# A change to a kernel

A Trainium2 kernel in raw Bass. Each change is traced through the code before it is run; then its result is given, and at the end why.

## The inputs

From the reference program:

~~~python
kernel_name = 'mk_seq_preln_d1_jaxref_r8_93ebb0'
_drawn_inputs = setup_inputs
def setup_inputs(seed: int=0):
    np.random.seed(seed)
    _w = jnp.asarray
    def _L0_attn_setup():
        import jax, jax.numpy as jnp
        import numpy as np
        from jax import lax
        N_EMBD = 128
        N_HEAD = 16
        HEAD_DIM = N_EMBD // N_HEAD
        EPS = 1e-06
        B, T = (4, 256)
        def _feature_map(x):
            return jax.nn.elu(x) + 1.0
        key = jax.random.key(seed)
        ks = jax.random.split(key, 5)
        scale = 1.0 / np.sqrt(N_EMBD)
        return {'x': jax.random.normal(ks[0], (B, T, N_EMBD), jnp.float32), 'W_attn': jax.random.normal(ks[1], (N_EMBD, 3 * N_EMBD), jnp.float32) * scale, 'b_attn': jax.random.normal(ks[2], (3 * N_EMBD,), jnp.float32) * 0.01, 'W_proj': jax.random.normal(ks[3], (N_EMBD, N_EMBD), jnp.float32) * scale, 'b_proj': jax.random.normal(ks[4], (N_EMBD,), jnp.float32) * 0.01}
    _L0_attn_in = _L0_attn_setup()
    def _L0_ffn_setup():
        import jax, jax.numpy as jnp
        import numpy as np
        B, S, D = (4, 256, 128)
        EXP = 4
        H = EXP * D
        E = 8
        TOP_K = 2
        key = jax.random.key(seed)
        ks = jax.random.split(key, 8)
        scale1 = 1.0 / np.sqrt(D)
        scale2 = 1.0 / np.sqrt(H)
        x = jax.random.normal(ks[0], (B, S, D), dtype=jnp.float32)
        W1 = jax.random.uniform(ks[1], (E, D, H), jnp.float32, -scale1, scale1)
        b1 = jax.random.uniform(ks[2], (E, H), jnp.float32, -scale1, scale1)
        W2 = jax.random.uniform(ks[3], (E, H, D), jnp.float32, -scale2, scale2)
        b2 = jax.random.uniform(ks[4], (E, D), jnp.float32, -scale2, scale2)
        Wr = jax.random.uniform(ks[5], (D, E), jnp.float32, -scale1, scale1)
        br = jax.random.uniform(ks[6], (E,), jnp.float32, -scale1, scale1)
        return {'input_emb': x, 'W1': W1, 'b1': b1, 'W2': W2, 'b2': b2, 'Wr': Wr, 'br': br}
    _L0_ffn_in = _L0_ffn_setup()
    _d = {'L0_attn_x': _L0_attn_in['x'], 'L0_attn_W_attn': _L0_attn_in['W_attn'], 'L0_attn_b_attn': _L0_attn_in['b_attn'], 'L0_attn_W_proj': _L0_attn_in['W_proj'], 'L0_attn_b_proj': _L0_attn_in['b_proj'], 'L0_ffn_W1': _L0_ffn_in['W1'], 'L0_ffn_b1': _L0_ffn_in['b1'], 'L0_ffn_W2': _L0_ffn_in['W2'], 'L0_ffn_b2': _L0_ffn_in['b2'], 'L0_ffn_Wr': _L0_ffn_in['Wr'], 'L0_ffn_br': _L0_ffn_in['br']}
    _x0 = _d['L0_attn_x']
    _d['L0_attn_x'] = jax.random.normal(jax.random.fold_in(jax.random.key(seed), 1), (16, 256, 128), dtype=_x0.dtype)
    del _x0
    return _d
def setup_inputs(seed=0):
    import zlib
    import numpy as np
    out = dict(_drawn_inputs(seed))
    spreads = {}
    factors = {'L0_attn_b_attn': 3.594, 'L0_attn_b_proj': 3.761, 'L0_ffn_b1': 3.826, 'L0_ffn_b2': 3.225}
    for name, (base, spread) in spreads.items():
        noise = np.random.default_rng([zlib.crc32(name.encode()), seed]).standard_normal(out[name].shape)
        drawn = base * np.exp(spread * noise) if base else spread * noise
        out[name] = jnp.asarray(drawn.astype(out[name].dtype))
    for name, factor in factors.items():
        out[name] = (out[name] * factor).astype(out[name].dtype)
    return out
~~~

## The kernel

This version passes the check below. Parts that the changes do not touch are left out, as marked.

~~~python
from contextlib import ExitStack
import concourse.bass as bass
from concourse import mybir
F32 = mybir.dt.float32
F16 = mybir.dt.float16
BF16 = mybir.dt.bfloat16
I32 = mybir.dt.int32
ALU = mybir.AluOpType
ACT = mybir.ActivationFunctionType
AX = mybir.AxisListType
def block_kernel(nc, x_d, wqkv_d, bqkv_d, wproj_d, bproj_d, w1_d, b1_d, w2_d, b2_d, wr_d, br_d, out_d):
    P = 128
    SEQS, T, D = x_d.shape
    NT = SEQS * T // P
    U = SEQS
    TPU = T // P
    H, DH = 16, D // 16
    E, _, HID = w1_d.shape
    HC = HID // P
    LN_EPS, DEN_EPS = 1e-5, 1e-6
    LOADS = 4
    TPL = NT // LOADS
    UPL = TPL // TPU
# ... lines 24 to 31 left out
    B_ROWS = 96
    AHEAD = 4
    TOP = 2
    GPB = 2
    SLOTS = GPB * P
# ... lines 37 to 43 stand in the diff
    G_LAST = [G_U0[g] + GROUPS[g] - 1 for g in range(NG)]
    assert sum(GROUPS) == U
    ended_by = {G_LAST[g]: g for g in range(NG)}
    in_group = [g for g in range(NG) for _ in range(GROUPS[g])]
    SCATTERS = 2 * NT
    W_CHUNK = 2
    XG = 4
# ... lines 51 to 59 stand in the diff
        def sem(name):
            return ctx.enter_context(nc.semaphore(name))
        ps = ctx.enter_context(nc.psum_tensor("ps", [P, 8, 512], F32))
        x = sb("x", [P, NT, D])
# ... lines 64 to 71 stand in the diff
        wraw = sb("wraw", [P, 2 * E * HID])
        kvt = sb("kvt", [P, RING, TPU, KVN])
        qk = sb("qk", [P, NT, 2 * D])
        v = sb("v", [P, NT, D])
        work = sb("work", [P, TPU * NPL * D])
# ... lines 77 to 83 stand in the diff
        b1s = sb("b1s", [P, E * HC])
# ... lines 85 to 87 left out
        ident = sb("ident", [P, P])
        tri = sb("tri", [P, P])
        ones = sb("ones", [P, P])
# ... lines 91 to 95 left out
        ints = sb("ints", [P, NT], I32)
        col_i = sb("col_i", [P, 1], I32)
        col = sb("col", [P, 1])
# ... lines 99 to 105 stand in the diff
        shift = sb("shift", [P, 2, NT])
# ... lines 107 to 109 left out
        xsT = sb("xsT", [P, 3, T])
# ... lines 111 to 117 stand in the diff
        prod = sb("prod", [P, TOP, max(GROUPS) * TPU, E])
        pos_f = sb("pos_f", [P, TOP, NT])
        pos_i = sb("pos_i", [P, TOP, NT], I32)
        sc = sb("sc", [P, 24])
        wm = sb("wm", [P, 2, E])
# ... lines 123 to 132 stand in the diff
        w2p = w2[:, :, :, :, :].rearrange("p e c w d -> p (e c) w d")
# ... lines 134 to 137 left out
        def places(region):
            at = [0]
            def place(n, dt=F32):
                words = n if dt in (F32, I32) else n // 2
                at[0] += words
                assert at[0] <= region.shape[1]
                piece = region[:, at[0] - words:at[0]]
# ... lines 145 to 153 stand in the diff
        pre = in_w(2 * HC * SLOTS).rearrange("p (b c n) -> p b c n", b=2, c=HC)
        hh = in_w(2 * HC * SLOTS, F16).rearrange("p (b c n) -> p b c n", b=2, c=HC)
        hl = in_w(2 * HC * SLOTS, F16).rearrange("p (b c n) -> p b c n", b=2, c=HC)
        xg_w = in_w(XG * GPB * ROW).rearrange("p (b n) -> p b n", b=XG)
        xg = xg_w.rearrange("p b (g w) -> p b g w", g=GPB)
# ... lines 159 to 164 left out
        w2_in = sem("w2_in")
# ... lines 166 to 176 stand in the diff
        shift_done = sem("shift_done")
        norm_done = sem("norm_done")
# ... lines 179 to 201 left out
        yT_out = sem("yT_out")
        proj_done = sem("proj_done")
        x2_done = sem("x2_done")
# ... lines 205 to 212 left out
        x2T_out = sem("x2T_out")
        lg_done = sem("lg_done")
        lg_out = sem("lg_out")
        picked_done = sem("picked_done")
        rank_done = sem("rank_done")
        rank_out = sem("rank_out")
# ... lines 219 to 221 left out
        diag_done = sem("diag_done")
        spread_done = sem("spread_done")
        table_done = sem("table_done")
        loaded = [sem(f"loaded{b}") for b in range(XG)]
        yid_done = sem("yid_done")
# ... lines 227 to 230 left out
        hi_done = sem("hi_done")
        lo_done = sem("lo_done")
        down_done = sem("down_done")
        y_out = sem("y_out")
        y_scattered = [sem(f"y_scattered{b}") for b in range(2)]
        y_in = [sem(f"y_in{g}") for g in range(LOADS)]
        gap_done = sem("gap_done")
        gexp_done = sem("gexp_done")
        mix_half = sem("mix_half")
# ... lines 240 to 242 left out
        def tiles(t, u):
            return t[:, u * TPU:(u + 1) * TPU]
# ... lines 245 to 248 left out
        def slots_of(g):
            first = G_U0[g] * TPU + g
            return slice(first, first + group_tiles(g) + 1)
        def turns_before(g):
            return sum(2 if n > 2 else 1 for n in GROUPS[:g])
# ... lines 254 to 256 left out
        def _(sp):
            for g in range(LOADS):
                sp.dma_start(x[:, g * TPL:(g + 1) * TPL, :], xv[:, g * TPL:(g + 1) * TPL, :]).then_inc(x_in[g], 16)
# ... lines 260 to 269 stand in the diff
            sp.dma_start(b2p[:, :, :], b2_parts).then_inc(b2_in, 16)
            sp.wait_ge(table_done, 2)
# ... lines 272 to 274 left out
            for n in range(NBLK):
# ... lines 276 to 278 left out
                if n >= XG:
                    sp.wait_ge(turn_done, n - XG + 1)
                    sp.wait_ge(yid_done, n - XG + 1)
                sp.dma_start(xg_w[:, b, :], x_rows[bass.ds(row, SLOTS), :].rearrange("(p g) w -> p (g w)", g=GPB)
                             ).then_inc(loaded[b], 16)
            for b in range(2):
                sp.wait_ge(y_scattered[b], 16 * GPB * len(range(b, NBLK, 2)))
            for g in range(LOADS):
                gt = slice(g * TPL, (g + 1) * TPL)
                sp.dma_start(yg[:, gt], yv[:, gt]).then_inc(y_in[g], 16)
            for t in range(0, NT, 2):
                sp.wait_ge(mix_done, t + 2)
                sp.dma_start(ov[:, t:t + 2, :], x[:, t:t + 2, :]).then_inc(out_done, 16)
            sp.wait_ge(out_done, 16 * (NT // 2))
        @block.gpsimd
        def _(pool):
            nc.gpsimd.memset(ident[:], 0.0).then_inc(pchain, 1)
            nc.gpsimd.memset(ones[:], 1.0).then_inc(pchain, 1)
            nc.gpsimd.memset(neghalf[:], -0.5).then_inc(const_done, 1)
            nc.gpsimd.memset(neg1[:], -1.0).then_inc(const_done, 1)
# ... lines 299 to 305 stand in the diff
            nc.gpsimd.affine_select(out=tri[:], in_=ones[:], compare_op=ALU.is_ge, fill=0.0, base=0,
# ... lines 307 to 319 stand in the diff
            nc.gpsimd.iota(ints[:, 0:E], [[1, E]], base=0, channel_multiplier=0).then_inc(late_done, 1)
            nc.gpsimd.iota(col_i[:], [[0, 1]], base=0, channel_multiplier=1).then_inc(late_done, 1)
            pool.wait_ge(late_done, 5)
# ... lines 323 to 328 left out
            nc.gpsimd.tensor_scalar(iota8[:], iota[:], float(-E), None, ALU.add).then_inc(late_done, 1)
            nc.gpsimd.tensor_scalar(base_h[:, :, :], iota[0:1, :].unsqueeze(1).broadcast_to([1, max(GROUPS) * TPU, E]),
                                    float(REGION), None, ALU.mult).then_inc(late_done, 1)
# ... lines 332 to 343 stand in the diff
                if u >= RING:
# ... lines 345 to 360 left out
            def layer_norm_2(g):
                gt = tiles_of(g)
                pool.wait_ge(stats2_done, g + 1)
                nc.gpsimd.tensor_tensor(rstd[:, 1, gt], lnt[:, 4, gt], neghalf[:, gt], ALU.pow).then_inc(rstd2_done, 1)
                pool.wait_ge(rstd2_done, g + 1)
                nc.gpsimd.tensor_tensor(shift[:, 1, gt], lnt[:, 3, gt], rstd[:, 1, gt], ALU.mult).then_inc(shift2_done, 1)
            def scatter_x(n):
# ... lines 368 to 370 left out
                pool.wait_ge(xl_done, t // TPU + 1)
# ... lines 372 to 384 stand in the diff
                if s + 2 < U:
                    kv_products(s + 2)
                if s >= 1:
# ... lines 388 to 410 stand in the diff
                                                 ).then_inc(y_scattered[n % 2], 16)
            for n in range(NBLK):
# ... lines 413 to 424 stand in the diff
                act.wait_ge(shift_done, u // UPL + 1)
                if u >= AHEAD:
                    act.wait_ge(xT_done, u - AHEAD + 1)
                for a in range(TPU):
                    t = u * TPU + a
                    ins = nc.scalar.activation(xn1[:, u % AHEAD, a], x[:, t], ACT.Identity, bias=shift[:, 0, t:t + 1],
                                               scale=rstd[:, 0, t:t + 1])
                ins.then_inc(norm_done, 1)
            def features(u):
# ... lines 434 to 437 left out
                nc.scalar.activation(e_s[:, par].rearrange("p t d -> p (t d)"), ps[:, 2 + par, :], ACT.Exp, bias=neg1[:, :]
# ... lines 439 to 445 stand in the diff
                features(u)
                if u + AHEAD < U:
# ... lines 448 to 459 left out
            def copy_yT(u):
                act.wait_ge(yT_done, u + 1)
                if u >= 2:
                    act.wait_ge(proj_done, u - 1)
                nc.scalar.activation(xT_s[:, u % 2, :], ps[:, 6, 0:T], ACT.Copy).then_inc(yT_out, 1)
            def copy_x2(u):
                act.wait_ge(proj_done, u + 1)
                nc.scalar.activation(tiles(x, u), ps[:, 7, 0:T].rearrange("p (a d) -> p a d", a=TPU), ACT.Copy).then_inc(x2_done, 1)
            def norm_2(g):
                act.wait_ge(shift2_done, g + 1)
                for i in range(GROUPS[g]):
                    u = G_U0[g] + i
                    if u >= 4:
                        act.wait_ge(xl_done, u - 3)
                        act.wait_ge(x2T_done, turns_before(in_group[u - 4] + 1))
                    for a in range(TPU):
                        t = u * TPU + a
                        ins = nc.scalar.activation(xs[:, u % 4, a], x[:, t], ACT.Identity, bias=shift[:, 1, t:t + 1],
                                                   scale=rstd[:, 1, t:t + 1])
                    ins.then_inc(xs_done, 1)
                    act.wait_ge(xs_done, u + 1)
                    nc.scalar.activation(tiles(rows_h, u)[:, :, 0:D], xs[:, u % 4], ACT.Copy).then_inc(xh_done, 1)
            def copy_x2T(g):
                n = min(GROUPS[g], 2) * T
                act.wait_ge(x2T_done, turns_before(g) + 1)
                if g >= 1:
                    act.wait_ge(lg_done, g)
                nc.scalar.activation(xsT[:, 0:2, :].rearrange("p u t -> p (u t)")[:, 0:n], ps[:, 6, 0:n], ACT.Copy).then_inc(x2T_out, 1)
                if GROUPS[g] > 2:
                    act.wait_ge(x2T_done, turns_before(g) + 2)
                    nc.scalar.activation(xsT[:, 2, :], ps[:, 7, 0:T], ACT.Copy).then_inc(x2T_out, 1)
            def copy_logits(g):
                act.wait_ge(lg_done, g + 1)
                nc.scalar.activation(lg[:, tiles_of(g), :], ps[:, 7, 0:group_tiles(g) * E].rearrange("p (t e) -> p t e", e=E),
# ... lines 494 to 515 stand in the diff
                act.wait_ge(turn_done, n + 1)
# ... lines 517 to 523 left out
                nc.scalar.activation(hh[:, n % 2], pre[:, n % 2], ACT.Relu).then_inc(hi_done, 1)
            def copy_y(n):
                act.wait_ge(down_done, n + 1)
                if n >= XG:
                    act.wait_ge(y_scattered[n % 2], 16 * GPB * ((n - XG) // 2 + 1))
                nc.scalar.activation(ysb[:, n % XG], ps[:, 6 + n % 2, 0:GPB * D].rearrange("p (g d) -> p g d", g=GPB),
                                     ACT.Copy).then_inc(y_out, 1)
            copy_turned(0)
            copy_turned(1)
# ... lines 533 to 542 left out
        def _(dve):
            count = {"chain": 0}
            def link(ins):
                count["chain"] += 1
                ins.then_inc(chain, 1)
                dve.wait_ge(chain, count["chain"])
            def moments(t0, t1, sign):
# ... lines 550 to 554 left out
                link(nc.vector.scalar_tensor_tensor(out=l[5], in0=l[1], scalar=0.25, in1=l[1], op0=ALU.mult, op1=ALU.mult))
                nc.vector.tensor_scalar(l[3], l[0], 0.5 * sign, None, ALU.mult)
# ... lines 557 to 568 stand in the diff
                nc.vector.tensor_copy(out[0:1], twice(bias_high[0:1, cols])).then_inc(bias_done, 1)
                nc.vector.tensor_copy(out[32:33], twice(bias_mid[32:33, cols])).then_inc(bias_done, 1)
                nc.vector.tensor_tensor(out[64:65], twice(bias_rest[64:65, cols]), twice(bias_mid[64:65, cols]),
# ... lines 572 to 578 stand in the diff
            def group_moments(g):
                dve.wait_ge(bn_done, (g + 1) * TPL)
# ... lines 581 to 676 left out
            def moments_2(g):
                gt = tiles_of(g)
                dve.wait_ge(bn2_done, gt.stop)
                moments(gt.start, gt.stop, -1.0)
                variance(gt.start, gt.stop, 1.0 / X_SCALE ** 2).then_inc(stats2_done, 1)
            def split_low(g):
                for u in range(G_U0[g], G_LAST[g] + 1):
                    dve.wait_ge(xh_done, u + 1)
                    nc.vector.tensor_tensor(tiles(rows_h, u)[:, :, D:2 * D], xs[:, u % 4], tiles(rows_h, u)[:, :, 0:D],
                                            ALU.subtract).then_inc(xl_done, 1)
            def choose(g):
                gt = tiles_of(g)
# ... lines 689 to 706 stand in the diff
                    nc.vector.tensor_reduce(picked[:, mine.stop, :], picked[:, mine, :].rearrange("p t e -> p e t"), AX.X,
                                            ALU.add).then_inc(picked_done, 1)
            def positions(g):
                gt = tiles_of(g)
                n = group_tiles(g)
                dve.wait_ge(rank_done, g + 1)
                rank = ps[:, 7, T:T + n * E].rearrange("p (t e) -> p t e", e=E)
                ins = nc.vector.tensor_tensor(prod[:, :, 0:n, :], hot[:, :, gt, :], rank.unsqueeze(1).broadcast_to([P, TOP, n, E]),
                                              ALU.mult)
                ins.then_inc(rank_out, 1)
# ... lines 717 to 749 stand in the diff
                link(nc.vector.tensor_copy(cnt8[:, 1], ps[:, 6, 0:E]))
                link(nc.vector.tensor_scalar(cnt_i[:, :], cnt8[:, 1], float(SLOTS - 1), None, ALU.add))
# ... lines 752 to 764 left out
                link(nc.vector.scalar_tensor_tensor(out=t1[:, 7:8], in0=t1[:, 1:2], scalar=float(REGION), in1=t1[:, 6:7],
                                                    op0=ALU.mult, op1=ALU.add))
                nc.vector.tensor_scalar(t1[:, 8:9], t1[:, 1:2], float(E - 1), None, ALU.min).then_inc(chain, 1)
# ... lines 768 to 779 stand in the diff
            dve.wait_ge(gexp_done, 1)
            link(nc.vector.tensor_scalar(r1[:, 2, :], r1[:, 4, :], 1.0, None, ALU.add))
# ... lines 782 to 797 left out
            def hidden_low(n):
# ... lines 799 to 801 left out
                nc.vector.scalar_tensor_tensor(out=hl[:, n % 2], in0=pre[:, n % 2], scalar=0.0, in1=hh[:, n % 2],
                                               op0=ALU.max, op1=ALU.subtract).then_inc(lo_done, 1)
            def y_rows_of(n):
# ... lines 805 to 812 stand in the diff
            hidden_pre(0)
            for n in range(NBLK):
# ... lines 815 to 819 left out
            def mix(t):
# ... lines 821 to 825 left out
                nc.vector.scalar_tensor_tensor(out=xt, in0=yg[:, t, 1], scalar=r1[:, 7, t:t + 1], in1=xt,
                                               op0=ALU.mult, op1=ALU.add).then_inc(mix_done, 1)
            for t in range(NT):
# ... lines 829 to 835 stand in the diff
                    pe.wait_ge(xT_out, u - 1)
                for a in range(TPU):
                    ins = nc.tensor.transpose(ps[:, u % 2, a * P:(a + 1) * P], xn1[:, u % AHEAD, a], ident[:, :])
                ins.then_inc(xT_done, 1)
# ... lines 840 to 846 stand in the diff
                if u >= 2:
# ... lines 848 to 853 left out
                for a in range(TPU):
# ... lines 855 to 857 left out
                    ins = nc.tensor.matmul(ps[:, 4 + par, a * D:(a + 1) * D], xT, wqkv[:, 2 * D:3 * D],
# ... lines 859 to 884 left out
            def turn_y(u):
# ... lines 886 to 888 left out
                for a in range(TPU):
                    ins = nc.tensor.transpose(ps[:, 6, a * P:(a + 1) * P], y_s[:, u % 2, a], ident[:, :])
                ins.then_inc(yT_done, 1)
            def proj(u):
# ... lines 893 to 900 stand in the diff
                                           start=False, stop=(a == TPU - 1))
                ins.then_inc(proj_done, 1)
            def turn_x2(g, bank, first, n, spaced):
                for i in range(n):
                    u = first + i
                    pe.wait_ge(xs_done, u + 1)
                    for a in range(TPU):
# ... lines 908 to 942 stand in the diff
                nc.tensor.matmul(o, before_h[:, :], flat(picked[:, mine.start + 1:mine.stop, :]), start=False, stop=False)
                for i in range(n):
                    tail = picked[:, mine.start + i, :].unsqueeze(1).broadcast_to([P, n - i, E])
                    ins = nc.tensor.matmul(ps[:, 7, T + i * E:T + n * E].rearrange("p (t e) -> p t e", e=E), ones_h[:, :], tail,
                                           start=False, stop=(i == n - 1))
                ins.then_inc(rank_done, 1)
            pe.wait_ge(xT_out, U)
            pe.wait_ge(phi_done, U)
# ... lines 951 to 983 stand in the diff
            pe.wait_ge(table_done, 2)
# ... lines 985 to 1065 left out
~~~

## The check

Each version is built for the chip and then run in the instruction-level simulator with its race detector on. The run must end, and the outputs must be finite and agree with the reference within bounds. A version can fail by a data race, a semaphore race, a deadlock, NaN or inf, wrong values, a read of memory that it has not written, or a refusal by the build. The simulator fills memory that was never written with NaN and refuses most reads of bytes that still belong to an earlier tile. The race detector takes semaphore waits and drains, with what follows from them, as order. Queue order serves between TensorE's matmuls and transposes, except in the row-tile case below; on another engine it does not order a compute instruction's write after an earlier compute instruction's read, whatever the distance. It also counts as data races, when nothing orders them, two engines on one PSUM bank and 32-partition quadrant, reads included; two matmuls from different row tiles of one tiling mode into one bank and quadrant; and two Pool instructions in which different Q7 cores both read or both write the same 16 partitions, the cores being counted from each operand's start partition. A wait on an engine's compute instruction covers its earlier compute instructions. Most reads of SBUF or PSUM bytes last written under another tensor's name are refused, padding included.

## Change 1, to the kernel above

~~~diff
--- before.py
+++ after.py
@@ -37,7 +37,7 @@
     NBLK = TOP * NT // GPB + E - 1
     REGION = NT * P
     ROW = D + 2
-    TRASH = TOP * NT * P
+    YROWS = TOP * NT * P
     GROUPS = [3, 3, 3, 2, 2, 2, 1]
     NG = len(GROUPS)
     G_U0 = [sum(GROUPS[:g]) for g in range(NG)]
@@ -51,9 +51,9 @@
     xv = x_d.rearrange("s (a p) d -> p (s a) d", p=P)
     ov = out_d.rearrange("s (a p) d -> p (s a) d", p=P)
     x_rows = nc.dram_tensor("x_rows", [E * REGION + SLOTS, ROW], F32).ap()
-    y_rows = nc.dram_tensor("y_rows", [TRASH + SLOTS + 1, D], F32).ap()
+    y_rows = nc.dram_tensor("y_rows", [YROWS + NBLK * SLOTS + 1, D], F32).ap()
     b2_parts = nc.dram_tensor("b2_parts", [3, E, D], BF16).ap()
-    yv = y_rows[0:TRASH, :].rearrange("(p t c) d -> p t c d", p=P, c=TOP)
+    yv = y_rows[0:YROWS, :].rearrange("(p t c) d -> p t c d", p=P, c=TOP)
     with ExitStack() as ctx:
         def sb(name, shape, dt=F32):
             return ctx.enter_context(nc.sbuf_tensor(name, shape, dt))
@@ -64,8 +64,8 @@
         wqkv = sb("wqkv", [P, 3 * D])
         wproj = sb("wproj", [P, D])
         wr = sb("wr", [P, E])
-        br = sb("br", [1, E])
-        br_s = sb("br_s", [1, E])
+        br = sb("br", [P, E])
+        br_s = sb("br_s", [P, E])
         w1h = sb("w1h", [P, E, HID], F16)
         w1l = sb("w1l", [P, E, HID], F16)
         w2 = sb("w2", [P, E, HC, 2, D], F16)
@@ -77,7 +77,7 @@
         rows = sb("rows", [P, NT, ROW])
         bias_qk = sb("bias_qk", [B_ROWS, TPU, 2 * D], BF16)
         bias_v = sb("bias_v", [B_ROWS, TPU, D], BF16)
-        bias_p = sb("bias_p", [B_ROWS, TPU, D], BF16)
+        bproj = sb("bproj", [P, D])
         ones_b = sb("ones_b", [B_ROWS, P], BF16)
         b1r = sb("b1r", [E * HC, P])
         b1T = sb("b1T", [P, E * HC])
@@ -99,7 +99,13 @@
         iota = sb("iota", [P, E])
         iota8 = sb("iota8", [P, E])
         base_h = sb("base_h", [1, max(GROUPS) * TPU, E], F16)
-        trash = sb("trash", [P, GPB, ROW])
+        empty = sb("empty", [P, GPB, ROW])
+        slot_i = sb("slot_i", [P, NBLK, GPB], I32)
+        slot_f = sb("slot_f", [P, GPB])
+        spare = sb("spare", [P, NBLK, GPB])
+        aside = sb("aside", [P, NBLK, GPB])
+        outside = sb("outside", [P, 2, NBLK, GPB])
+        ytok = sb("ytok", [P, 2, GPB])
         st = sb("st", [P, NT, 6])
         lnt = sb("lnt", [P, 7, NT])
         rstd = sb("rstd", [P, 2, NT])
@@ -111,7 +117,7 @@
         nd = sb("nd", [P, 2, TPU, NPL * H])
         rd = sb("rd", [P, 2, TPU, H])
         lg = sb("lg", [P, NT, E])
-        r8 = sb("r8", [P, 3, NT, E])
+        r8 = sb("r8", [P, 3, max(GROUPS) * TPU, E])
         hot = sb("hot", [P, TOP, NT, E])
         r1 = sb("r1", [P, 8, NT])
         picked = sb("picked", [P, NT + NG + 1, E], F16)
@@ -123,10 +129,10 @@
         cnt8 = sb("cnt8", [P, 2, E])
         cnt_i = sb("cnt_i", [P, E], I32)
         t8 = sb("t8", [P, 4, 2, E])
-        t1 = sb("t1", [P, 12])
-        diag = sb("diag", [P, 3, NBLK])
+        t1 = sb("t1", [P, 16])
+        diag = sb("diag", [P, 5, NBLK])
         table_i = sb("table_i", [P, 2, NBLK], I32)
-        table_f = sb("table_f", [P, NBLK])
+        table_f = sb("table_f", [P, 3, NBLK])
         yid = sb("yid", [P, XG, GPB], I32)
         wf = wraw[:, :].rearrange("p (w n) -> p w n", w=2)
         wf2 = wf[:, 1].rearrange("p (n d) -> p n d", d=D)
@@ -145,9 +151,9 @@
                 return piece if dt == F32 else piece.bitcast(dt)
             return place
         in_xs = places(xs[0:B_ROWS].rearrange("p b t d -> p (b t d)"))
-        bias_in, bias_rest = in_xs(4 * D), in_xs(4 * D)
+        bias_in, bias_rest = in_xs(3 * D), in_xs(3 * D)
         in_xsT = places(xsT[0:B_ROWS].rearrange("p b t -> p (b t)"))
-        bias_high, bias_mid = in_xsT(4 * D, BF16), in_xsT(4 * D, BF16)
+        bias_high, bias_mid = in_xsT(3 * D, BF16), in_xsT(3 * D, BF16)
         in_hot = places(hot[0:E].rearrange("p c t e -> p (c t e)"))
         b2r, b2s, b2f = in_hot(D), in_hot(D), in_hot(D)
         in_w = places(wraw[:, :])
@@ -166,11 +172,12 @@
         small_in = [sem(f"small_in{g}") for g in range(7)]
         const_done = sem("const_done")
         late_done = sem("late_done")
-        trash_done = sem("trash_done")
-        trash_out = sem("trash_out")
+        empty_done = sem("empty_done")
+        empty_out = sem("empty_out")
         pchain = sem("pchain")
         chain = sem("chain")
         bias_done = sem("bias_done")
+        xb_done = sem("xb_done")
         bn_done = sem("bn_done")
         stats_done = sem("stats_done")
         rstd_done = sem("rstd_done")
@@ -260,10 +267,10 @@
             sp.dma_start(wf[:, 0, :].rearrange("p (e h) -> p e h", e=E), w1_d.rearrange("e d h -> d e h")).then_inc(w1_in, 16)
             sp.dma_start(wf[:, 1, :].rearrange("p (e c d) -> p e c d", e=E, c=HC),
                          w2_d.rearrange("e (c p) d -> p e c d", p=P)).then_inc(w2_in, 16)
-            sp.wait_ge(trash_done, 4)
+            sp.wait_ge(empty_done, 1)
             for e in range(E + 1):
                 sp.dma_start(x_rows[e * REGION:e * REGION + SLOTS, :].rearrange("(p g) w -> p g w", g=GPB),
-                             trash[:, :, :]).then_inc(trash_out, 16)
+                             empty[:, :, :]).then_inc(empty_out, 16)
             sp.wait_ge(b2_done, 1)
             sp.dma_start(b2_parts.rearrange("r e d -> e r d"), b2hml[:, :, :]).then_inc(b2_in, 16)
             sp.wait_ge(b2_in, 16)
@@ -299,7 +306,6 @@
             nc.gpsimd.memset(ones_b[:], 1.0).then_inc(const_done, 1)
             nc.gpsimd.memset(bias_qk[:], 0.0).then_inc(const_done, 1)
             nc.gpsimd.memset(bias_v[:], 0.0).then_inc(const_done, 1)
-            nc.gpsimd.memset(bias_p[:], 0.0).then_inc(const_done, 1)
             pool.wait_ge(pchain, 2)
             nc.gpsimd.affine_select(out=ident[:], in_=ident[:], compare_op=ALU.not_equal, fill=1.0, base=0,
                                     pattern=[[-1, P]], channel_multiplier=1).then_inc(const_done, 1)
@@ -307,13 +313,14 @@
                                     pattern=[[1, P]], channel_multiplier=-1).then_inc(const_done, 1)
             def layer_norm_1(g):
                 gt = slice(g * TPL, (g + 1) * TPL)
-                pool.wait_ge(const_done, 8)
+                pool.wait_ge(const_done, 7)
                 pool.wait_ge(stats_done, g + 1)
                 nc.gpsimd.tensor_tensor(rstd[:, 0, gt], lnt[:, 4, gt], neghalf[:, gt], ALU.pow).then_inc(rstd_done, 1)
                 pool.wait_ge(rstd_done, g + 1)
                 nc.gpsimd.tensor_tensor(shift[:, 0, gt], lnt[:, 3, gt], rstd[:, 0, gt], ALU.mult).then_inc(shift_done, 1)
-            for g in range(LOADS):
-                layer_norm_1(g)
+            layer_norm_1(0)
+            layer_norm_1(1)
+            nc.gpsimd.memset(empty[:, :, :], 0.0).then_inc(empty_done, 1)
             nc.gpsimd.memset(ones3[:], 1.0).then_inc(late_done, 1)
             nc.gpsimd.memset(ones_h[:], 1.0).then_inc(late_done, 1)
             nc.gpsimd.memset(picked[:, 0, :], 0.0).then_inc(late_done, 1)
@@ -332,12 +339,21 @@
             nc.gpsimd.iota(ints[:, :], [[TOP, NT]], base=0, channel_multiplier=TOP * NT).then_inc(late_done, 1)
             pool.wait_ge(late_done, 12)
             nc.gpsimd.tensor_copy(rows[:, :, D], ints[:, :]).then_inc(late_done, 1)
-            nc.gpsimd.memset(trash[:, :, :], 0.0).then_inc(trash_done, 1)
-            pool.wait_ge(trash_done, 1)
-            nc.gpsimd.memset(trash[:, :, D + 1], float(-E)).then_inc(trash_done, 1)
-            for g in range(GPB):
-                nc.gpsimd.tensor_scalar(trash[:, g, D:D + 1], col[:, :], float(GPB), float(TRASH + g), ALU.mult, ALU.add
-                                        ).then_inc(trash_done, 1)
+            nc.gpsimd.iota(slot_i[:, :, :], [[SLOTS, NBLK], [1, GPB]], base=0, channel_multiplier=GPB).then_inc(late_done, 1)
+            pool.wait_ge(late_done, 14)
+            nc.gpsimd.tensor_copy(slot_f[:, :], slot_i[:, 0, :]).then_inc(late_done, 1)
+            nc.gpsimd.tensor_scalar(spare[:, :, :], slot_i[:, :, :], float(YROWS), None, ALU.add).then_inc(late_done, 1)
+            def add_bproj(g):
+                gt = slice(g * TPL, (g + 1) * TPL)
+                pool.wait_ge(small_in[1], 16)
+                pool.wait_ge(norm_done, (g + 1) * UPL)
+                nc.gpsimd.tensor_tensor(x[:, gt], x[:, gt], bproj[:, :].unsqueeze(1).broadcast_to([P, TPL, D]),
+                                        ALU.add).then_inc(xb_done, 1)
+            layer_norm_1(2)
+            add_bproj(0)
+            layer_norm_1(3)
+            for g in range(1, LOADS):
+                add_bproj(g)
             def kv_products(u):
                 pool.wait_ge(phi_done, u + 1)
                 pool.wait_ge(v_done, u + 1)
@@ -372,13 +388,13 @@
                 nc.gpsimd.indirect_dma_start(out=x_rows, out_offset=bass.IndirectOffsetOnAxis(ap=pos_i[:, c, t:t + 1], axis=0),
                                              in_=rows[:, t, :], in_offset=None).then_inc(x_scattered[c], 16)
             def scatters_at(s):
-                ready = [n for n in range(SCATTERS) if G_LAST[in_group[n // TOP // TPU]] + 3 <= s]
+                ready = [n for n in range(SCATTERS) if G_LAST[in_group[n // TOP // TPU]] + 5 <= s]
                 return len(ready)
             kv_products(0)
             kv_products(1)
             pool.wait_ge(wmax_done, 3)
             nc.gpsimd.partition_all_reduce(sc[:, 4:7], sc[:, 0:3], P, bass.bass_isa.ReduceOp.max).then_inc(wall_done, 1)
-            pool.wait_ge(trash_out, 16 * (E + 1))
+            pool.wait_ge(empty_out, 16 * (E + 1))
             sent, low = 0, 0
             for s in range(U):
                 pool.wait_ge(step_done, s)
@@ -388,23 +404,22 @@
                     for n in range(low, min(low + 4, 2 * E)):
                         weights_low(n)
                     low = min(low + 4, 2 * E)
-                if s - 1 in ended_by:
-                    layer_norm_2(ended_by[s - 1])
+                if s - 2 in ended_by:
+                    layer_norm_2(ended_by[s - 2])
                 more = min(scatters_at(s), sent + (4 if s + 2 < U else 8))
                 for n in range(sent, more):
                     scatter_x(n)
                 sent = more
-            first = SCATTERS - TOP * TPU * (GROUPS[-1] + GROUPS[-2])
-            for n in range(sent, first + 2):
+            layer_norm_2(NG - 2)
+            first = SCATTERS - TOP * TPU * sum(GROUPS[-3:])
+            for n in range(sent, first):
                 scatter_x(n)
             layer_norm_2(NG - 1)
-            for n in range(first + 2, SCATTERS):
+            for n in range(first, SCATTERS):
                 scatter_x(n)
             def scatter_y(n):
                 pool.wait_ge(y_out, n + 1)
                 pool.wait_ge(yid_done, n + 1)
-                if n >= 1:
-                    pool.wait_ge(y_scattered[(n - 1) % 2], 16 * GPB * ((n - 1) // 2 + 1))
                 for g in range(GPB):
                     nc.gpsimd.indirect_dma_start(out=y_rows, in_=ysb[:, n % XG, g], in_offset=None,
                                                  out_offset=bass.IndirectOffsetOnAxis(ap=yid[:, n % XG, g:g + 1], axis=0)
@@ -413,12 +428,12 @@
                 scatter_y(n)
         @block.scalar
         def _(act):
-            act.dma_start(bias_in[:, 0:3 * D], bqkv_d.partition_broadcast(B_ROWS)).then_inc(small_in[0], 16)
-            act.dma_start(bias_in[:, 3 * D:4 * D], bproj_d.partition_broadcast(B_ROWS)).then_inc(small_in[0], 16)
+            act.dma_start(bias_in[:, :], bqkv_d.partition_broadcast(B_ROWS)).then_inc(small_in[0], 16)
             act.dma_start(wqkv[:, :], wqkv_d).then_inc(wq_in, 16)
+            act.dma_start(bproj[:, :], bproj_d.partition_broadcast(P)).then_inc(small_in[1], 16)
             act.dma_start(wproj[:, :], wproj_d).then_inc(small_in[2], 16)
             act.dma_start(wr[:, :], wr_d).then_inc(small_in[3], 16)
-            act.dma_start(br[:, :], br_d.partition_broadcast(1)).then_inc(small_in[4], 16)
+            act.dma_start(br[:, :], br_d.partition_broadcast(P)).then_inc(small_in[4], 16)
             act.dma_start(b1r[:, :], b1_d.rearrange("e (c p) -> (e c) p", p=P)).then_inc(small_in[5], 16)
             act.dma_start(b2r[:, :], b2_d).then_inc(small_in[6], 16)
             def norm(u):
@@ -439,7 +454,7 @@
                                      ).then_inc(exp_done, 1)
                 nc.scalar.activation(tiles(v, u), ps[:, 4 + par, 0:T].rearrange("p (a d) -> p a d", a=TPU), ACT.Copy
                                      ).then_inc(v_done, 1)
-            act.wait_ge(const_done, 8)
+            act.wait_ge(const_done, 7)
             for u in range(AHEAD):
                 norm(u)
             for u in range(U):
@@ -494,22 +509,22 @@
                                      ACT.Copy).then_inc(lg_out, 1)
             act.wait_ge(scale_done, 1)
             nc.scalar.activation(b1s[:], b1T[:], ACT.Copy, scale=sc[:, 17:18]).then_inc(b1s_done, 1)
-            for s in range(U + 2):
-                g = ended_by.get(s - 2)
-                if s == U:
-                    copy_x2(U - 1)
-                if g is not None:
-                    norm_2(g)
-                    copy_x2T(g)
+            for s in range(U):
+                if s - 3 in ended_by:
+                    copy_x2T(ended_by[s - 3])
                 if s < E // W_CHUNK:
                     for e in range(s * W_CHUNK, (s + 1) * W_CHUNK):
                         cast_weights(e)
-                if g is not None:
-                    copy_logits(g)
-                if s < U:
-                    copy_yT(s)
-                if s < U - 1:
-                    copy_x2(s)
+                if s - 3 in ended_by:
+                    copy_logits(ended_by[s - 3])
+                copy_yT(s)
+                copy_x2(s)
+                if s - 2 in ended_by:
+                    norm_2(ended_by[s - 2])
+            for g in (NG - 2, NG - 1):
+                norm_2(g)
+                copy_x2T(g)
+                copy_logits(g)
             act.wait_ge(gap_done, 1)
             nc.scalar.activation(r1[:, 4, :], r1[:, 3, :], ACT.Exp, scale=1.0 / X_SCALE).then_inc(gexp_done, 1)
             def copy_turned(n):
@@ -557,12 +572,12 @@
                 link(nc.vector.scalar_tensor_tensor(out=l[6], in0=l[2], scalar=1.0 / D, in1=l[5], op0=ALU.mult, op1=ALU.add))
             def variance(t0, t1, scale):
                 return nc.vector.tensor_scalar(lnt[:, 4, t0:t1], lnt[:, 6, t0:t1], LN_EPS, scale, ALU.add, ALU.mult)
-            dve.wait_ge(small_in[0], 32)
+            dve.wait_ge(small_in[0], 16)
             link(nc.vector.tensor_scalar(bias_in[:, 0:2 * D], bias_in[:, 0:2 * D], 1.0, None, ALU.add))
             link(nc.vector.tensor_copy(bias_high[:, :], bias_in[:, :]))
             link(nc.vector.tensor_tensor(bias_rest[:, :], bias_in[:, :], bias_high[:, :], ALU.subtract))
             link(nc.vector.tensor_copy(bias_mid[:, :], bias_rest[:, :]))
-            dve.wait_ge(const_done, 8)
+            dve.wait_ge(const_done, 7)
             def bias_pieces(out, cols):
                 n = cols.stop - cols.start
                 twice = lambda a: a.unsqueeze(1).broadcast_to([1, TPU, n])
@@ -572,7 +587,6 @@
                                         ALU.subtract).then_inc(bias_done, 1)
             bias_pieces(bias_qk, slice(0, 2 * D))
             bias_pieces(bias_v, slice(2 * D, 3 * D))
-            bias_pieces(bias_p, slice(3 * D, 4 * D))
             def stats(t0, t1):
                 for t in range(t0, t1):
                     nc.vector.bn_stats(st[:, t, :], x[:, t, :]).then_inc(bn_done, 1)
@@ -689,18 +703,19 @@
                 n = group_tiles(g)
                 over_e = lambda a: a.unsqueeze(2).broadcast_to([P, n, E])
                 iota_t = iota8[:, :].unsqueeze(1).broadcast_to([P, n, E])
-                scratch = r8[:, 0, gt, :]
+                scratch = r8[:, 0, 0:n, :]
                 def top(values, best, where, onehot):
                     link(nc.vector.tensor_reduce(best, values, AX.X, ALU.max))
                     link(nc.vector.tensor_tensor(scratch, values, over_e(best), ALU.is_equal))
-                    link(nc.vector.tensor_tensor(r8[:, 2, gt, :], iota_t, scratch, ALU.mult))
-                    link(nc.vector.tensor_reduce(where, r8[:, 2, gt, :], AX.X, ALU.min))
+                    link(nc.vector.tensor_tensor(r8[:, 2, 0:n, :], iota_t, scratch, ALU.mult))
+                    link(nc.vector.tensor_reduce(where, r8[:, 2, 0:n, :], AX.X, ALU.min))
                     link(nc.vector.tensor_tensor(onehot, iota_t, over_e(where), ALU.is_equal))
                 dve.wait_ge(lg_out, g + 1)
+                link(nc.vector.tensor_tensor(lg[:, gt, :], lg[:, gt, :], br_s[:, :].unsqueeze(1).broadcast_to([P, n, E]), ALU.add))
                 top(lg[:, gt, :], r1[:, 0, gt], rows[:, gt, D + 1], hot[:, 0, gt, :])
-                link(nc.vector.scalar_tensor_tensor(out=r8[:, 1, gt, :], in0=hot[:, 0, gt, :], scalar=-3.4e38, in1=lg[:, gt, :],
+                link(nc.vector.scalar_tensor_tensor(out=r8[:, 1, 0:n, :], in0=hot[:, 0, gt, :], scalar=-3.4e38, in1=lg[:, gt, :],
                                                     op0=ALU.mult, op1=ALU.add))
-                top(r8[:, 1, gt, :], r1[:, 1, gt], r1[:, 6, gt], hot[:, 1, gt, :])
+                top(r8[:, 1, 0:n, :], r1[:, 1, gt], r1[:, 6, gt], hot[:, 1, gt, :])
                 mine = slots_of(g)
                 link(nc.vector.tensor_tensor(picked[:, mine.start + 1:mine.stop, :], hot[:, 0, gt, :], hot[:, 1, gt, :], ALU.add))
                 with nc.allow_low_precision(reason="counts of at most 32 tiles, exact in fp16"):
@@ -717,33 +732,34 @@
                 dve.wait_ge(rank_out, g + 1)
                 link(nc.vector.tensor_reduce(pos_f[:, :, gt], prod[:, :, 0:n, :], AX.X, ALU.add))
                 nc.vector.tensor_copy(pos_i[:, :, gt], pos_f[:, :, gt]).then_inc(pos_done, 1)
-            dve.wait_ge(late_done, 13)
+            dve.wait_ge(late_done, 16)
             for s in range(U):
                 for a in range(TPU):
                     multiply(s, a)
                 if s >= 1:
                     statistics(s - 1)
-                if s - 1 in ended_by:
-                    moments_2(ended_by[s - 1])
                 reduce(s, 0)
-                if s - 3 in ended_by:
-                    positions(ended_by[s - 3])
                 reduce(s, 1)
                 quotient(s)
                 if s == 0:
                     scales()
-                if s - 2 in ended_by:
-                    split_low(ended_by[s - 2])
-                    choose(ended_by[s - 2])
+                if s - 5 in ended_by:
+                    positions(ended_by[s - 5])
+                if s - 1 in ended_by:
+                    moments_2(ended_by[s - 1])
+                if s - 3 in ended_by:
+                    split_low(ended_by[s - 3])
+                if s - 4 in ended_by:
+                    choose(ended_by[s - 4])
                 dve.sem_inc(step_done, 1)
-            split_low(NG - 2)
-            choose(NG - 2)
-            positions(NG - 2)
+            choose(NG - 3)
             statistics(U - 1)
             moments_2(NG - 1)
-            split_low(NG - 1)
-            choose(NG - 1)
-            positions(NG - 1)
+            positions(NG - 3)
+            for g in (NG - 2, NG - 1):
+                split_low(g)
+                choose(g)
+                positions(g)
             def block_table():
                 full, ends, sums, mine = t8[:, 0, 0], t8[:, 1, 0], cnt8, t8[:, 2]
                 dve.wait_ge(cnt_done, 1)
@@ -768,12 +784,26 @@
                 link(nc.vector.tensor_scalar(t1[:, 9:10], t1[:, 1:2], float(-E), None, ALU.add))
                 count["chain"] += 1
                 dve.wait_ge(chain, count["chain"])
-                for i in range(3):
+                nc.vector.scalar_tensor_tensor(out=t1[:, 10:11], in0=t1[:, 4:5], scalar=float(SLOTS), in1=t1[:, 6:7],
+                                               op0=ALU.mult, op1=ALU.subtract).then_inc(chain, 1)
+                link(nc.vector.tensor_tensor(t1[:, 11:12], t1[:, 3:4], t1[:, 6:7], ALU.subtract))
+                count["chain"] += 1
+                dve.wait_ge(chain, count["chain"])
+                for i in range(5):
                     nc.vector.tensor_scalar(diag[:, i, :], ident[:, 0:NBLK], t1[:, 7 + i:8 + i], None, ALU.mult).then_inc(diag_done, 1)
                 dve.wait_ge(spread_done, 1)
-                spread = ps[:, 6, 0:3 * NBLK].rearrange("p (i n) -> p i n", i=3)
+                spread = ps[:, 6, 0:5 * NBLK].rearrange("p (i n) -> p i n", i=5)
                 nc.vector.tensor_copy(table_i[:, :, :], spread[:, 0:2, :]).then_inc(table_done, 1)
-                nc.vector.tensor_copy(table_f[:, :], spread[:, 2, :]).then_inc(table_done, 1)
+                nc.vector.tensor_copy(table_f[:, :, :], spread[:, 2:5, :]).then_inc(table_done, 1)
+                dve.wait_ge(table_done, 2)
+                over_n = slot_f[:, :].unsqueeze(1).broadcast_to([P, NBLK, GPB])
+                over_g = lambda i: table_f[:, i, :].unsqueeze(2).broadcast_to([P, NBLK, GPB])
+                nc.vector.tensor_tensor(outside[:, 0], over_n, over_g(1), ALU.is_lt).then_inc(chain, 1)
+                nc.vector.tensor_tensor(outside[:, 1], over_n, over_g(2), ALU.is_ge).then_inc(chain, 1)
+                count["chain"] += 2
+                dve.wait_ge(chain, count["chain"])
+                link(nc.vector.tensor_tensor(outside[:, 0], outside[:, 0], outside[:, 1], ALU.max))
+                link(nc.vector.tensor_tensor(aside[:, :, :], outside[:, 0], spare[:, :, :], ALU.mult))
             block_table()
             dve.wait_ge(table_done, 2)
             nc.vector.tensor_tensor(r1[:, 3, :], r1[:, 1, :], r1[:, 0, :], ALU.subtract).then_inc(gap_done, 1)
@@ -805,8 +835,9 @@
                 dve.wait_ge(loaded[n % XG], 16 * (n // XG + 1))
                 if n >= XG:
                     dve.wait_ge(y_scattered[n % 2], 16 * GPB * ((n - XG) // 2 + 1))
-                nc.vector.scalar_tensor_tensor(out=yid[:, n % XG, :], in0=xg[:, n % XG, :, D + 1], scalar=table_f[:, n:n + 1],
-                                               in1=xg[:, n % XG, :, D], op0=ALU.not_equal, op1=ALU.add).then_inc(yid_done, 1)
+                link(nc.vector.scalar_tensor_tensor(out=ytok[:, n % 2, :], in0=xg[:, n % XG, :, D + 1], scalar=table_f[:, 0, n:n + 1],
+                                                    in1=xg[:, n % XG, :, D], op0=ALU.not_equal, op1=ALU.add))
+                nc.vector.tensor_tensor(yid[:, n % XG, :], ytok[:, n % 2, :], aside[:, n, :], ALU.max).then_inc(yid_done, 1)
             dve.wait_ge(b1s_done, 1)
             y_rows_of(0)
             y_rows_of(1)
@@ -829,7 +860,7 @@
                 mix(t)
         @block.tensor
         def _(pe):
-            pe.wait_ge(const_done, 8)
+            pe.wait_ge(const_done, 7)
             def turn_x(u):
                 pe.wait_ge(norm_done, u + 1)
                 if u >= 2:
@@ -840,7 +871,7 @@
             turn_x(0)
             turn_x(1)
             pe.wait_ge(wq_in, 16)
-            pe.wait_ge(bias_done, 9)
+            pe.wait_ge(bias_done, 6)
             def qkv(u):
                 par = u % 2
                 pe.wait_ge(xT_out, u + 1)
@@ -893,8 +924,7 @@
                 if u >= 1:
                     pe.wait_ge(x2_done, u)
                 o = ps[:, 7, 0:T]
-                nc.tensor.matmul(o, ones_b[:, :], bias_p[:, :, :].rearrange("p a d -> p (a d)"), start=True, stop=False)
-                nc.tensor.matmul(o, ident[:, :], tiles(x, u).rearrange("p a d -> p (a d)"), start=False, stop=False)
+                nc.tensor.matmul(o, ident[:, :], tiles(x, u).rearrange("p a d -> p (a d)"), start=True, stop=False)
                 pe.wait_ge(yT_out, u + 1)
                 for a in range(TPU):
                     ins = nc.tensor.matmul(ps[:, 7, a * P:(a + 1) * P], xT_s[:, u % 2, a * P:(a + 1) * P], wproj[:, :],
@@ -908,35 +938,33 @@
                         at = (i * TPU + a) * P
                         ins = nc.tensor.transpose(ps[:, bank, at:at + P], xs[:, u % 4, a], ident[:, :])
                 ins.then_inc(x2T_done, 1)
+            def ranked_by(s):
+                return len([g for g in range(NG) if G_LAST[g] + 5 <= s]) if s < U else NG - 3 if s == U else NG - 2
             def turn_group(g):
-                pe.wait_ge(yT_out, min(G_LAST[g] + 2, U))
+                pe.wait_ge(yT_out, min(G_LAST[g] + 3, U))
                 turn_x2(g, 6, G_U0[g], min(GROUPS[g], 2), 0)
                 if GROUPS[g] > 2:
-                    pe.wait_ge(x2_done, min(G_LAST[g] + 2, U))
-                    if g >= 1:
-                        pe.wait_ge(rank_out, g)
+                    pe.wait_ge(x2_done, min(G_LAST[g] + 3, U))
+                    if ranked_by(G_LAST[g] + 3):
+                        pe.wait_ge(rank_out, ranked_by(G_LAST[g] + 3))
                     turn_x2(g, 7, G_U0[g] + 2, 1, 0)
             def logits(g):
                 pe.wait_ge(x2T_out, turns_before(g + 1))
-                pe.wait_ge(x2_done, min(G_LAST[g] + 2, U))
-                if g >= 1:
-                    pe.wait_ge(rank_out, g)
+                pe.wait_ge(x2_done, min(G_LAST[g] + 3, U))
+                if ranked_by(G_LAST[g] + 3):
+                    pe.wait_ge(rank_out, ranked_by(G_LAST[g] + 3))
                 pe.wait_ge(small_in[3], 16)
                 for i in range(group_tiles(g)):
                     o = ps[:, 7, i * E:(i + 1) * E]
                     at = i % TPU * P
-                    nc.tensor.matmul(o, ones[0:1, :], br_s[:, :], start=True, stop=False)
-                    ins = nc.tensor.matmul(o, xsT[:, i // TPU, at:at + P], wr[:, :], start=False, stop=True)
+                    ins = nc.tensor.matmul(o, xsT[:, i // TPU, at:at + P], wr[:, :], start=True, stop=True)
                 ins.then_inc(lg_done, 1)
             def ranks(g):
                 n = group_tiles(g)
                 mine = slots_of(g)
                 pe.wait_ge(picked_done, g + 1)
                 pe.wait_ge(lg_out, g + 1)
-                if g < NG - 2:
-                    pe.wait_ge(x2_done, G_LAST[g] + 3)
-                elif g == NG - 2:
-                    pe.wait_ge(x2_done, U)
+                pe.wait_ge(x2_done, min(G_LAST[g] + 5, U))
                 o = ps[:, 7, T:T + n * E]
                 flat = lambda t: t.rearrange("p t e -> p (t e)")
                 nc.tensor.matmul(o, ones_h[0:1, :], flat(base_h[:, 0:n, :]), start=True, stop=False)
@@ -951,33 +979,36 @@
             pe.wait_ge(v_done, U)
             pe.wait_ge(b1T_out, 1)
             pe.wait_ge(small_in[2], 16)
+            pe.wait_ge(xb_done, LOADS)
             prefix(0, 0)
             prefix(0, 1)
             for s in range(U):
                 if s + 1 < U:
                     prefix(s + 1, 0)
+                if s - 5 in ended_by:
+                    ranks(ended_by[s - 5])
                 if s - 3 in ended_by:
-                    ranks(ended_by[s - 3])
-                if s - 2 in ended_by:
-                    turn_group(ended_by[s - 2])
+                    turn_group(ended_by[s - 3])
                 if s + 1 < U:
                     prefix(s + 1, 1)
-                if s - 2 in ended_by:
-                    logits(ended_by[s - 2])
-                    pe.wait_ge(lg_out, ended_by[s - 2] + 1)
-                    pe.wait_ge(x2T_out, turns_before(ended_by[s - 2] + 1))
                 if s - 3 in ended_by:
-                    pe.wait_ge(rank_out, ended_by[s - 3] + 1)
+                    logits(ended_by[s - 3])
+                    pe.wait_ge(lg_out, ended_by[s - 3] + 1)
+                    pe.wait_ge(x2T_out, turns_before(ended_by[s - 3] + 1))
+                if s - 5 in ended_by:
+                    pe.wait_ge(rank_out, ended_by[s - 5] + 1)
                 turn_y(s)
                 proj(s)
+            ranks(NG - 3)
             for g in (NG - 2, NG - 1):
+                pe.wait_ge(rank_out, g)
                 turn_group(g)
                 logits(g)
                 ranks(g)
             pe.wait_ge(picked_done, NG)
             nc.tensor.matmul(ps[:, 6, 0:E], ones_h[:, :], picked[:, NT + NG, :], start=True, stop=True).then_inc(cnt_done, 1)
-            pe.wait_ge(diag_done, 3)
-            nc.tensor.matmul(ps[:, 6, 0:3 * NBLK], ones[:, :], diag[:, :, :].rearrange("p i n -> p (i n)"),
+            pe.wait_ge(diag_done, 5)
+            nc.tensor.matmul(ps[:, 6, 0:5 * NBLK], ones[:, :], diag[:, :, :].rearrange("p i n -> p (i n)"),
                              start=True, stop=True).then_inc(spread_done, 1)
             pe.wait_ge(wlo_done, 2 * E)
             pe.wait_ge(b2_in, 32)
~~~

### Trace

1. The hunks, in diff order.
   - `TRASH` becomes `YROWS`. `y_rows` grows to `YROWS + NBLK*SLOTS + 1` rows.
   - `br` and `br_s` go to 128 partitions. `bias_p` is replaced by `bproj` [P, D].
   - `trash` becomes `empty`. New: `slot_i`, `slot_f`, `spare`, `aside`, `outside`, `ytok`.
   - `r8` shrinks to one group. `t1`, `diag` and `table_f` grow.
   - Bias places shrink to 3*D. `xb_done` is new, and the trash semaphores are renamed.
   - SP waits `empty_done` 1. Pool drops one memset (`const_done` 8 to 7), reorders `layer_norm_1`, and adds the slot iota and `add_bproj`.
   - The group stages (layer norm 2, scatter, norm_2, split, choose, positions, ranks) move one or two steps later.
   - `scatter_y` loses its wait on scatter n-1.
   - DVE adds the router bias in `choose`, extends `block_table`, and forms `yid` in two steps.
   - PE drops the bias matmuls of `proj` and `logits`, waits `xb_done`, and spreads 5*NBLK columns.

2. Counts. `const_done` loses one memset, so 7 is right. `bias_done` gets two calls of three, 6. `late_done` gets iota (14), copy (15) and scalar (16), matching `dve.wait_ge(late_done, 16)`. `small_in[0]` has one DMA, 16. `diag_done` gets 5 increments. All agree.

3. Space. `r8` goes from 3*32*8*4 = 3072 to 3*6*8*4 = 576 bytes, a gain of 2496. The additions are `slot_i`, `spare` and `aside` 312 each, `outside` 624, `diag` and `table_f` 312 each, and about 40 small bytes, near 2224. `bproj` takes 512, as `bias_p` did. A row tile of one partition already reserves its bytes on all partitions. No growth of note. The spread output is 195 fp32 columns, within one bank.

4. Residual bias. Can `add_bproj` change `x` before a reader is done? It waits `norm_done` (g+1)*4, so the ACT norms have read it; the norms depend on `shift_done`, which follows the statistics. `proj` reads after `pe.wait_ge(xb_done, LOADS)`. Deadlock? `add_bproj(0)` needs norms 0 to 3, which need only `layer_norm_1(0)`; `layer_norm_1(2)` and `(3)` come before the calls that need them. As printed, the norms need transposes and `features`, not `kv_products`. Closed.

5. Group pipeline, first and middle trips. `G_LAST` is 2, 5, 8, 10, 12, 14, 15. For g=0: moments at s=3, `layer_norm_2` at 4, `norm_2` at 4, `split_low` and turn at 5, `choose` at 6, `ranks` and `positions` at 7.
   - PE at s=5 waits `yT_out` 5 and `x2_done` 5, supplied by ACT steps 0 to 4.
   - At s=7 `ranks(0)` waits `x2_done` 7, from steps 0 to 6, and `picked_done` 1 from step 6.
   - PE then waits `rank_out` 1 before `turn_y(7)`; DVE reaches `positions(0)` after its own `quotient(7)`, whose prefixes precede that wait.
   No cycle there.

6. Group pipeline, tail. At s=15, g=3 is ranked, g=4 turned and split, and the moments of g=5 are done. After the loop DVE runs `choose(4)`, `statistics(15)`, `moments_2(6)`, `positions(4)`. PE runs `ranks(4)`, then waits `rank_out` 5. Pool runs `layer_norm_2(5)`, any scatters n < 64 - 4*5 = 44 not yet sent (units 0 to 10, groups 0 to 3, positioned by s=15), then `layer_norm_2(6)`. ACT runs `norm_2(5)`, whose `xs` slots held units 9 and 10, already turned and split. Each wait has an earlier producer. Closed.

7. PSUM bank 7. Can DVE read ranks while ACT reads columns 0:T? `ranks` waits `x2_done` min(G_LAST+5, U), so earlier copies are over, and the next `proj` follows the `rank_out` wait. In the tail `pe.wait_ge(rank_out, g)` precedes `turn_group(g)`. Closed.

8. Router bias. `br_s` is now read on all 128 partitions. The line that scales `br` is left out, so its partition range is not shown; nothing printed contradicts it. The in-place `lg` add is linked, and PE no longer reads `br_s`.

9. Destination ids. Slot p*2+g matches the load's `(p g)` layout. `spare` runs from 8192 to 8192+39*256-1 = 18175, inside 18177 rows and exact in fp32. A slot before `t1[10]` or from `t1[11]` on is sent aside; `ytok` is then below 8192, so the max selects `spare`. The meanings of `t1[3]`, `t1[4]` and `t1[6]` are in left-out lines. If they are count, block within the expert and sliding start, every row is unique and the old WAW reason for serial scatters is gone.
   `ytok[:, n % 2]` is rewritten at n+2 after the link of n+1, which covers the earlier read. Closed.

10. The removed wait. Old code: scatter n waited `y_scattered[(n - 1) % 2]` for all of n-1, so at most one block's pair of DMAs was in flight. Now Pool waits only for `y_out` and `yid_done`. Each block gives 2*16 = 32 to `y_scattered[n % 2]`.
   The readers keep thresholds: `act.wait_ge(y_scattered[n % 2], 16 * GPB * ((n - XG) // 2 + 1))` in `copy_y`, and the same in `y_rows_of`.
   For n=4 this is `y_scattered[0] >= 32`, meant as "scatter 0 has landed". The increments on that semaphore come from scatters 0, 2, 4 and so on. Is scatter 2 held until 0 is complete? It needs `y_out` 3 and `yid_done` 3. `copy_y(2)` comes before `copy_y(4)` on ACT and has no `y_scattered` wait, because 2 < XG. `yid` 2 has none either. So scatter 2 can be issued with scatter 0 still in flight.

11. Does Pool's queue order them? The Trainium skill's DMA page states that DMAs through one queue are not ordered in completion, and that when two DMAs in flight share a semaphore, early engine completions of the later can fill the count of the earlier; it asks for one semaphore per in-flight slot. Here there are four slots (`ysb`, `yid` with XG = 4) and two semaphores. A value of 32 can be 20 from scatter 0 and 12 from scatter 2. DVE would then overwrite `yid[:, 0]` and ACT `ysb[:, 0]` while scatter 0 still reads them.

12. A middle trip repeats it: n=20 waits `y_scattered[0] >= 32*9`, meant as scatters 0 to 16, while scatter 18 may contribute. At n=38 scatter 36 does. SP's last wait takes the full total, 32*20 and 32*19, and is unambiguous. `loaded[b]` has four semaphores, so it is not affected. No printed wait between block n-4 and block n-2 replaces the removed one.

13. Weighing. Schedule, counts, space and ids close as far as the printed lines show. The shared `y_scattered` semaphores stand open: the wait for n-XG can be met by increments of n-2. The data overlap on `yid` and `ysb` follows from that ambiguous wait, so the semaphore race is met first. The forecast is a semaphore race, with a remaining doubt whether the detector orders DMAs of one Pool queue.

Verdict before the run: it fails with a semaphore race (chance of passing: 17 in 100).

### Result

The version failed with a semaphore race.

~~~text
SemaphoreRace: Pool (I-1060) increments semaphore 187:y_scattered0 from 32 to 48 and is not ordered after DVE (I-3146)'s wait for it >= 32, which can be met by Pool (I-1044) (incremented it to 16), Pool (I-1047) (incremented it to 32) and also by Pool (I-1047) (incremented it to 32) and this update: on hardware the wait may pass after either.
~~~

## Trying a fix

Steps 10 to 12 found this fault. I-3146 is DVE's wait in `y_rows_of(4)`; I-1044 and I-1047 belong to scatter 0, I-1060 to scatter 2. One semaphore per slot of `yid` and `ysb` separates them and keeps the removed Pool wait removed.

~~~diff
--- before.py
+++ after.py
@@ -240,5 +240,5 @@
         down_done = sem("down_done")
         y_out = sem("y_out")
-        y_scattered = [sem(f"y_scattered{b}") for b in range(2)]
+        y_scattered = [sem(f"y_scattered{b}") for b in range(XG)]
         y_in = [sem(f"y_in{g}") for g in range(LOADS)]
         gap_done = sem("gap_done")
@@ -289,6 +289,6 @@
                 sp.dma_start(xg_w[:, b, :], x_rows[bass.ds(row, SLOTS), :].rearrange("(p g) w -> p (g w)", g=GPB)
                              ).then_inc(loaded[b], 16)
-            for b in range(2):
-                sp.wait_ge(y_scattered[b], 16 * GPB * len(range(b, NBLK, 2)))
+            for b in range(XG):
+                sp.wait_ge(y_scattered[b], 16 * GPB * len(range(b, NBLK, XG)))
             for g in range(LOADS):
                 gt = slice(g * TPL, (g + 1) * TPL)
@@ -424,5 +424,5 @@
                     nc.gpsimd.indirect_dma_start(out=y_rows, in_=ysb[:, n % XG, g], in_offset=None,
                                                  out_offset=bass.IndirectOffsetOnAxis(ap=yid[:, n % XG, g:g + 1], axis=0)
-                                                 ).then_inc(y_scattered[n % 2], 16)
+                                                 ).then_inc(y_scattered[n % XG], 16)
             for n in range(NBLK):
                 scatter_y(n)
@@ -541,5 +541,5 @@
                 act.wait_ge(down_done, n + 1)
                 if n >= XG:
-                    act.wait_ge(y_scattered[n % 2], 16 * GPB * ((n - XG) // 2 + 1))
+                    act.wait_ge(y_scattered[n % XG], 16 * GPB * (n // XG))
                 nc.scalar.activation(ysb[:, n % XG], ps[:, 6 + n % 2, 0:GPB * D].rearrange("p (g d) -> p g d", g=GPB),
                                      ACT.Copy).then_inc(y_out, 1)
@@ -835,5 +835,5 @@
                 dve.wait_ge(loaded[n % XG], 16 * (n // XG + 1))
                 if n >= XG:
-                    dve.wait_ge(y_scattered[n % 2], 16 * GPB * ((n - XG) // 2 + 1))
+                    dve.wait_ge(y_scattered[n % XG], 16 * GPB * (n // XG))
                 link(nc.vector.scalar_tensor_tensor(out=ytok[:, n % 2, :], in0=xg[:, n % XG, :, D + 1], scalar=table_f[:, 0, n:n + 1],
                                                     in1=xg[:, n % XG, :, D], op0=ALU.not_equal, op1=ALU.add))
~~~

Scatter n increments its slot's semaphore only after `y_out` and `yid_done` reach n + 1, hence after both waits for scatter n - 4, so no uncounted increment can meet them. SP's totals become 320 for three slots and 288 for the last. Two semaphores are added, likely within the 256 on the core, of which some are reserved. The risks are a left-out use of `y_scattered`, and an overlap of rows in `y_rows` that the first fault hid; destination rows appear unique by step 9. Chance of passing: 84 in 100.

The patched version passed the check.

The run confirms that four semaphores close the reported race; the patched version was not run on a chip. The left-out use of `y_scattered` and the hidden row overlap that the forecast feared did not show. Uniqueness "by step 9" is a guess at left-out lines, as that step makes it conditional. The patch cures the fault and gives up no overlap and no part of the change, only two more semaphores. No other place to mend is seen in the printed lines.

## Why change 1 failed

An increment that a wait did not count is safe if it is ordered after the wait, or after the increments that the wait counted. Before the change, `pool.wait_ge(y_scattered[(n - 1) % 2], ...)` gave the second order. The change took that order away and left none between scatter 2's increments and the wait for scatter 0. The DMA page of the Trainium skill asks for one semaphore per in-flight slot. A chip is exposed too. That failing version on a chip: not run.

The trace in hindsight. The trace's forecast of a semaphore race was right. Step 10 decided it, and step 11 gave the rule.

Step 1 is false where it counts "norm_2" among the stages that "move one or two steps later": it is keyed to `s - 2` before and after, and moves only from the start to the end of the step.

The recounted figures hold: 39 blocks, 195 columns, 18177 rows, 44 scatters, 32*9 at block 20, totals 32*20 and 32*19.

The message settles step 13's doubt: the Pool queue did not order these DMAs for the detector. Steps 8 and 9 rested on left-out lines (the `br` scaling, the meaning of `t1[3]`, `t1[4]`, `t1[6]`). The patched version keeps both and passes the check.

To carry over. When a change removes a wait that kept DMAs one at a time, recheck every partial-count wait on their semaphores. A DMA that increments the same semaphore without being counted by the wait must be ordered after that wait or after the increments that it counts. If it is ordered after neither, add such an order or give it another semaphore, for example one per buffer slot.
